# A change to a kernel

A Trainium2 kernel in raw Bass. Each change is traced through the code before it is run; then its result is given, and at the end why.

## The inputs

From the reference program:

~~~python
kernel_name = 'mk_audio_tower_d1_tok_aud1d512_r4_067c72'
~~~

The reference program's inputs, by name, type and shape:

~~~text
x: float32 [32, 40000]
L0_ffn_Wq: float32 [512, 128]
L0_ffn_bq: float32 [512]
L0_ffn_ln_g: float32 [64]
L0_ffn_ln_b: float32 [64]
L0_ffn_keys0: float32 [64, 32]
L0_ffn_keys1: float32 [64, 32]
L0_ffn_expert_down: float32 [4096, 128]
L0_ffn_expert_up: float32 [4096, 128]
~~~

## The kernel

This version passes the check below. Parts that the changes do not touch are left out, as marked.

~~~python
from contextlib import ExitStack
import numpy as np
import concourse.bass as bass
from concourse import mybir
F32 = mybir.dt.float32
BF16 = mybir.dt.bfloat16
I32 = mybir.dt.int32
U32 = mybir.dt.uint32
ALU = mybir.AluOpType
ACT = mybir.ActivationFunctionType
AX = mybir.AxisListType
D = 128
B, LEN = 32, 40000
NF = LEN // D + 1
TAIL = LEN - (NF - 1) * D
PAIRS = B // 2
PT = 2 * NF
NT = 5
START = [0, 128, 256, 384, PT - 128]
NTILES = PAIRS * NT
CH = [(0, 128), (128, 128), (256, NF - 256)]
H, QD, HALF, KEYS, TOP = 8, 64, 32, 64, 16
CAND = [(0, 1, 16, 0), (1, 1, 8, 16), (2, 2, 5, 24), (4, 4, 3, 34), (8, 8, 1, 46)]
NC = 54
NC8 = 38
FOLD = [(slice(34, 38), 0, 12), (slice(38, 42), 0, 8), (slice(42, 46), 0, 4), (slice(50, 54), 0, 4),
        (slice(46, 50), 1, 4), (slice(32, 34), 1, 12)]
NX, NY = 32, 4
NS = 4
NG, NQ = 4, 32
PICKED = -1000.0
SHIFT = 64.0
BASE = 768.0
RSQRT_MAGIC = float(0x5F3759DF)
RING = [0, 1, 0, 1, 2]
F_USES = [
    ["xT0", "hc0", "xnT0", "S00", "S02", "S11", "O0", "hT0", "P00", "P02", "VT0", "P10", "P12", "VT1", "ST1"],
    ["xT1", "hc1", "xnT1", "S01", "S10", "S12", "O1", "hT1", "P01", "P03", "P11", "P13", "VAR", "ST0"],
]
READ = {"VAR": ("stat_full", 1, 1), "ST0": ("stdT_full", 2, 1), "ST1": ("stdT_full", 2, 2)}
# ... lines 41 to 51 left out
def ring_use(k, t):
    return 2 * k + t // 2 if t < NT - 1 else k
def after(eng, sem, value):
    if isinstance(value, int) and value <= 0:
        return
    eng.wait_ge(sem, value)
def exists(k, t, lag):
    return not isinstance(k, int) or 0 <= NT * k + t - lag < NTILES
def build(nc, x, Wq, bq, ln_g, ln_b, keys0, keys1, down, up, ident_d, dct_d, indc_d, sel_d, row8_d, sel3_d, out):
    h2_dram = nc.dram_tensor("h2_scratch", [B * NF, D], F32).ap()
    out_rows = out.rearrange("b f d -> (b f) d")
    ctx = ExitStack()
    with ctx:
        def sb(name, shape, dt=F32):
            return ctx.enter_context(nc.sbuf_tensor(name, shape, dt))
        def pb(name, shape):
            return ctx.enter_context(nc.psum_tensor(name, shape, F32))
        def sem(name):
            return ctx.enter_context(nc.semaphore(name))
# ... lines 71 to 76 left out
        cpick = sb("cpick", [128, 1])
        cquart = sb("cquart", [128, 1])
        cdig = sb("cdig", [128, NS])
        c15 = sb("c15", [128, 80])
        WcT = sb("WcT", [128, 512])
        WK = sb("WK", [128, 1024])
        bKs = sb("bKs", [81, 1024], BF16)
        WB = indc[:, 4, 24:40]
        Bc2 = sb("Bc2", [128, 16])
        C2 = sb("C2", [128, 2])
# ... lines 87 to 93 left out
        kss = sb("kss", [64, 2])
        kxh = sb("kxh", [64, 2])
        ky = sb("ky", [64, 2])
        ka = sb("ka", [64, 2])
        KB = sb("KB", [128, 256])
        DT = sb("DT", [128, 128])
# ... lines 100 to 105 left out
        E = sb("E", [128, 2, 3, NF])
# ... lines 107 to 114 left out
        ss = [sb(f"ss{i}", [128, 6]) for i in (1, 2)]
        sv = [sb(f"sv{i}", [128, 6]) for i in (1, 2)]
        sxh = [sb(f"sxh{i}", [128, 6]) for i in (1, 2)]
        sy = [sb(f"sy{i}", [128, 6]) for i in (1, 2)]
        sa = sb("sa", [128, 40])
        v3 = sb("v3", [128, 40])
        xh3 = sb("xh3", [128, 40])
        y3 = sb("y3", [128, 40])
        std = sb("std", [128, 40])
        sdr = sb("sdr", [128, 40])
# ... lines 125 to 127 left out
        nA = sb("nA", [128, 80])
        nB = sb("nB", [128, 80])
        nC = sb("nC", [128, 80])
        nw = sb("nw", [128, 80])
        n2 = sb("n2", [128, 80])
        xh4 = sb("xh4", [128, 80])
        y4 = sb("y4", [128, 80])
        na = sb("na", [128, 80])
        rn = sb("rn", [128, 80])
        sraw = sb("sraw", [128, 3, 1024])
# ... lines 138 to 161 left out
        WD = sb("WD", [128, 3, 3 * NY, NQ])
        ws = sb("ws", [128, NY, NQ])
        GL = sb("GL", [128, NY, NT, NQ])
        G = sb("G", [128, NY, NQ])
# ... lines 166 to 192 left out
        SC = pb("SC", [128, 1024])
        U = pb("U", [128, 512])
        EB = pb("EB", [128, 512])
        STE = EB[:, 0:256]
        QB = [pb(f"QB{i}", [128, 512]) for i in range(2)]
        FO = QB[1][:, 384:512]
        FB = [pb(f"FB{i}", [128, 512]) for i in range(2)]
        names = """loaded head_loaded xin_zeroed zeroed wqT_full bmean_full wmean_full wcT_full bqc_in_full gbq_full bm_half bqT_full kss_part
            kseed_full knewton kn_full kbT_full dT_full weights_ready x_full xT_copied ss1_full sv1 seed1_full
            newton1 xn_full xnT_copied e_full rden_full h2c_full ss2_full sv2 seed2_full newton2 h2_full
            hid_full hidTn_full sq_full v3_full seed3_full newton3 std_full stdT_full hidT_full
            inner_full gelu_full gl_full hcs_full scores_full sraw_full eb_full
            rn_steps halves_full vs_full cs_full idxf_full ci_full c2_full zexp_full m_full wexp_full zs_full
            rz_full wz_full y_full st_full w1_full rest1_full w2_full rest2_full w3_full his_full lo_full
            beta_full alpha_full bw_full quads_full wd_full ws_steps g_full gd_full fo_full fin_full
            top_chain cand_chain identb_full wgn_psum wgn_full wk_psum wk_full bk_steps bks_psum bks_full
            wb_steps stat_full vt_full std_steps nrm_steps n2_steps seed4_full""".split()
        s = {n: sem(n) for n in names}
        h2_stored = [sem(f"h2_stored{b}") for b in range(2)]
        out_stored = [sem(f"out_stored{i}") for i in range(3)]
        res_full = [sem(f"res_full{i}") for i in range(3)]
        f_full = [sem("f0_full"), sem("f1_full")]
        def f_use(name):
            bank = 0 if name in F_USES[0] else 1
            return bank, F_USES[bank].index(name)
        def f_claim(eng, name, j):
            b, i = f_use(name)
            what, per, at = READ[F_USES[b][i - 1]]
            after(eng, s[what], per * (j if i else j - 1) + at)
            return FB[b]
        def f_wait(eng, name, j):
            b, i = f_use(name)
            eng.wait_ge(f_full[b], len(F_USES[b]) * j + i + 1)
            return FB[b]
# ... lines 227 to 236 left out
            def pair(k, fronts):
                for t in range(NT):
                    for p in range(4):
                        slot(k, t, p)
                        if fronts > 0:
                            front(k + 1, t, p)
                        if fronts > 1 and t == NT - 1 and p >= 2:
                            front(k + 2, -1, p)
# ... lines 245 to 280 left out
            def front(j, t, p):
                if (t, p) == (2, 0):
                    if not isinstance(j, int) or j + 1 < PAIRS:
                        load_x(j + 1)
                if (t, p) in ((2, 1), (2, 2)):
                    b = p - 1
                    row = (2 * j + b) * NF
                    sp.wait_ge(s["h2_full"], 2 * j + b + 1)
                    sp.dma_start(h2_dram[bass.ds(row, 256), :].rearrange("(c p) d -> p c d", c=2),
                                 h2n[:, b, 0:2, :]).then_inc(h2_stored[b], 16)
                    sp.dma_start(h2_dram[bass.ds(row + 256, NF - 256), :],
                                 h2n[0:NF - 256, b, 2, :]).then_inc(h2_stored[b], 16)
# ... lines 293 to 319 left out
            def transposes(name, j, src, rows_done):
                b = int(name[-1])
                bank = f_claim(pe, name, j)
                rows_done()
                for c, (st, n) in enumerate(CH):
                    last = nc.tensor.transpose(bank[:, st:st + n], src[0:n, b, c, 0:D], ident[0:n, 0:n])
                last.then_inc(f_full[f_use(name)[0]], 1)
# ... lines 327 to 395 left out
            def inner(k):
                pe.wait_ge(s["sraw_full"], NT * k + NT)
                for y in range(NY):
                    at = 160 * y if y < 3 else 512
                    for g in range(NG):
                        w = DT[:, y:128:NY]
                        last = mm(SC[32 * g:32 * g + 32, at:at + 160], w, hidT[:, :, NQ * g:NQ * g + NQ], start=True, stop=True)
                last.then_inc(s["inner_full"], 1)
            def scores(k1, t1):
                pe.wait_ge(s["hidT_full"], k1 + 1)
                pe.wait_ge(s["stdT_full"], 2 * k1 + 2)
                after(pe, s["sraw_full"], NT * k1 + t1)
                after(pe, s["gelu_full"], k1)
                for half in range(2):
                    cols = slice(512 * half, 512 * half + 512)
                    mm(SC[:, cols], hidT[:, t1, :], WK[:, cols], start=True, stop=False)
                    last = mm(SC[:, cols], stdT[:, t1, :], bKs[:, cols], start=False, stop=True)
                last.then_inc(s["scores_full"], 1)
            def rows(src, eye, dst, end):
                for a in range(2):
                    last = mm(dst[:, 128 * a:128 * a + 128], src[:, 16 * a:16 * a + 16, :].rearrange("p c h -> p (c h)"),
                              eye[:], start=(a == 0), stop=False, skip_group_check=True)
                for i, (cells, a, row) in enumerate(FOLD):
                    w = H * (cells.stop - cells.start)
                    last = mm(dst[8 * row:8 * row + w, 128 * a:128 * a + 128],
                              src[:, cells, :].rearrange("p c h -> p (c h)"), eye[:], start=False,
                              stop=(end and i == len(FOLD) - 1), skip_group_check=True)
                return last
            def less(buf, i):
                return mm(U[:, 0:256], minusb[:], wp[:, buf, i, :], start=False, stop=(i == 1), skip_group_check=True)
# ... lines 426 to 464 left out
            def late(t, p):
                if (t, p) == (0, 2):
                    pe.wait_ge(s["loaded"], 16 * 17)
                    for c in range(4):
                        last = nc.tensor.transpose(U[:, 128 * c:128 * c + 128], wq_in[:, c, :], ident[:])
                    last.then_inc(s["wqT_full"], 1)
                    nc.tensor.transpose(QB[0][:, 0:128], down_in[:], ident[:]).then_inc(s["dT_full"], 1)
                if (t, p) == (1, 2):
                    pe.wait_ge(s["bqc_in_full"], 1)
                    for c in range(4):
                        last = mm(QB[1][:, c:c + 1], bqB[0:1, 128 * c:128 * c + 128], ident[0:1, 0:1], start=True, stop=True)
                    last.then_inc(s["bqT_full"], 1)
                    pe.wait_ge(s["kn_full"], 4)
                    for i in range(4):
                        last = nc.tensor.transpose(SC[:, 64 * i:64 * i + 64], kp[:, i, :], ident[0:64, 0:64])
                    last.then_inc(s["kbT_full"], 1)
                    pe.wait_ge(s["weights_ready"], 5)
                if (t, p) == (1, 3):
                    for c in range(4):
                        nc.tensor.transpose(U[:, 128 * c:128 * c + 128], WgT[:, 128 * c:128 * c + 128], ident[:])
                    for c in range(4):
                        last = nc.tensor.transpose(EB[:, 9 * c:9 * c + 9], Bm[:, 128 * c:128 * c + 128], ident[0:9, 0:9])
                    last.then_inc(s["wgn_psum"], 1)
                if (t, p) == (2, 0):
                    pe.wait_ge(s["wgn_full"], 1)
                    for c in range(4):
                        mm(SC[:, 256 * c:256 * c + 256], WgN[:, c, :], KB[:], start=True, stop=True)
                    for c in range(4):
                        last = mm(QB[c // 2][0:9, 256 * (c % 2):256 * (c % 2) + 256], BmT[:, c, :], KB[:],
                                  start=True, stop=True)
                    last.then_inc(s["wk_psum"], 1)
                if (t, p) == (2, 3):
                    pe.wait_ge(s["wk_full"], 1)
                    pe.wait_ge(s["bk_steps"], 8)
                    pe.wait_ge(s["identb_full"], 3)
                    for half in range(2):
                        for i in range(3):
                            last = mm(SC[0:81, 512 * half:512 * half + 512], sel3b[:, i, :],
                                      bk[:, i, 512 * half:512 * half + 512], start=(i == 0), stop=(i == 2))
                    last.then_inc(s["bks_psum"], 1)
                if (t, p) == (4, 3):
                    pe.wait_ge(s["bks_full"], 1)
            drive(pe, slot, front, late)
        @block.scalar
        def _(act):
            A = nc.scalar.activation
            def setup():
                act.wait_ge(s["kbT_full"], 1)
                A(KB[:], SC[:, 0:256], ACT.Copy).then_inc(s["weights_ready"], 1)
                act.wait_ge(s["dT_full"], 1)
                A(DT[:], QB[0][:, 0:128], ACT.Copy).then_inc(s["weights_ready"], 1)
                act.wait_ge(s["bqT_full"], 1)
                A(bqc[:], QB[1][:, 0:4], ACT.Copy).then_inc(s["weights_ready"], 1)
                A(identb[:], ident[:], ACT.Copy).then_inc(s["identb_full"], 1)
                A(minusb[:], ident[:], ACT.Copy, scale=-1.0).then_inc(s["identb_full"], 1)
                act.wait_ge(s["weights_ready"], 5)
                act.wait_ge(s["zeroed"], 2)
                A(sel3b[:].rearrange("p j n -> p (j n)"), sel3[:], ACT.Copy).then_inc(s["identb_full"], 1)
            def squares(dst, src, over, b, done):
                for c, (st, n) in enumerate(CH):
                    last = A(over[0:n, b, c, 0:D], src(c, n), ACT.Square, accum_out=dst[0:n, 3 * b + c:3 * b + c + 1])
                last.then_inc(done, 1)
                return last
            def front(j, t, p):
# ... lines 529 to 540 left out
                        n = CH[2][1]
                        A(hcs[0:n, b, 2, :], bank[0:n, 258:387], ACT.Copy).then_inc(s["hcs_full"], 1)
                if (t, p) == (0, 2):
                    act.wait_ge(s["newton1"], 12 * j + 12)
                    act.wait_ge(s["hcs_full"], 2 * j + 2)
                    for b in range(2):
                        for c, (st, n) in enumerate(CH):
                            last = A(xns[0:n, b, c, 0:D], hcs[0:n, b, c, 0:D], ACT.Copy,
                                     scale=sy[0][0:n, 3 * b + c:3 * b + c + 1])
                        last.then_inc(s["xn_full"], 1)
                if (t, p) == (0, 3):
                    for b in range(2):
# ... lines 553 to 561 left out
                if (t, p) == (2, 0):
# ... lines 563 to 565 left out
                    for b in range(2):
                        after(act, h2_stored[b], 32 * j)
                        for c, (st, n) in enumerate(CH):
                            last = A(h2n[0:n, b, c, :], h2c[0:n, b, c, :], ACT.Identity, bias=hcs[0:n, b, c, D:D + 1])
                        last.then_inc(s["h2_full"], 1)
                if (t, p) == (2, 1):
                    act.wait_ge(s["newton2"], 12 * j + 12)
                    for b in range(2):
                        for c, (st, n) in enumerate(CH):
                            last = A(hid[0:n, b, c, :], h2c[0:n, b, c, :], ACT.Copy,
                                     scale=sy[1][0:n, 3 * b + c:3 * b + c + 1])
                        last.then_inc(s["hid_full"], 1)
                if (t, p) == (2, 2):
                    for b in range(2):
# ... lines 580 to 668 left out
            def late(t, p):
                if (t, p) == (1, 3):
                    setup()
                if (t, p) == (2, 0):
                    act.wait_ge(s["wgn_psum"], 1)
                    A(WgN[:].rearrange("p c d -> p (c d)"), U[:], ACT.Copy)
                    A(BmT[:].rearrange("p c h -> p (c h)"), EB[:, 0:36], ACT.Copy).then_inc(s["wgn_full"], 1)
                if (t, p) == (2, 1):
                    act.wait_ge(s["wk_psum"], 1)
                    A(WK[:], SC[:], ACT.Copy).then_inc(s["wk_full"], 1)
                if (t, p) == (3, 1):
                    act.wait_ge(s["bks_psum"], 1)
                    A(bKs[:], SC[0:81, :], ACT.Copy).then_inc(s["bks_full"], 1)
            drive(act, slot, front, late)
        @block.gpsimd
        def _(pool):
            tt = nc.gpsimd.tensor_tensor
            def newton(y, xh, a, c, sem_, base, end=None):
                i = 0
                for r in range(3):
                    for o, p0, p1, op in ((a, y, y, ALU.mult), (a, a, xh, ALU.mult), (a, a, c, ALU.add), (end if end is not None and r == 2 else y, y, a, ALU.mult)):
                        if i:
                            pool.wait_ge(sem_, base + i)
                        tt(o, p0, p1, op).then_inc(sem_, 1)
                        i += 1
            def setup():
                nc.gpsimd.memset(xin[:], 0.0).then_inc(s["xin_zeroed"], 1)
                nc.gpsimd.memset(ss[0][:], 1.0)
                nc.gpsimd.memset(ss[1][:], 1.0)
                nc.gpsimd.memset(c15[:], 1.5)
                nc.gpsimd.memset(one[:], 1.0)
                nc.gpsimd.memset(kp[:], 0.0).then_inc(s["zeroed"], 1)
                nc.gpsimd.memset(xns[:], 1.0)
                nc.gpsimd.memset(stdin[:], 0.0)
                nc.gpsimd.memset(Gd[:], 0.0)
                nc.gpsimd.memset(cneg64[:], -SHIFT)
                nc.gpsimd.memset(cpick[:], PICKED + 1.0)
                for c in range(NS):
                    nc.gpsimd.memset(cdig[:, c:c + 1], BASE - float(NY * NX // NS * c))
                nc.gpsimd.memset(cquart[:], -0.75).then_inc(s["zeroed"], 1)
                pool.wait_ge(s["zeroed"], 2)
                nc.gpsimd.memset(stdin[:, :, 0, :, 8:9], 1.0)
            def late(t, p):
                if (t, p) == (0, 1):
                    pool.wait_ge(s["kseed_full"], 1)
                    newton(ky[:], kxh[:], ka[:], c15[0:64, 0:2], s["knewton"], 0)
            def front(j, t, p):
                if (t, p) == (0, 2):
                    pool.wait_ge(s["seed1_full"], j + 1)
                    newton(sy[0][:], sxh[0][:], sa[:, 0:6], c15[:, 0:6], s["newton1"], 12 * j)
                if (t, p) == (2, 0):
                    pool.wait_ge(s["seed2_full"], j + 1)
                    newton(sy[1][:], sxh[1][:], sa[:, 0:6], c15[:, 0:6], s["newton2"], 12 * j)
                if (t, p) == (3, 3):
                    pool.wait_ge(s["seed3_full"], j + 1)
                    newton(y3[:], xh3[:], sa[:], c15[:, 0:40], s["newton3"], 12 * j)
                    pool.wait_ge(s["newton3"], 12 * j + 12)
                    tt(std[:], v3[:], y3[:], ALU.mult).then_inc(s["std_steps"], 1)
                    def parts(i):
                        return stdin[:, :, i, :, 0:H]
                    def thrice(a):
                        return a.rearrange("p (t h) -> p t h", t=NT).unsqueeze(2).to_broadcast([128, NT, 3, H])
                    by_tile = "p (t h) -> p t h"
                    pool.wait_ge(s["std_steps"], 5 * j + 1)
                    tt(parts(0), thrice(std[:]), thrice(one[:]), ALU.mult).then_inc(s["std_steps"], 1)
                    pool.wait_ge(s["std_steps"], 5 * j + 2)
                    tt(sdr[:].rearrange(by_tile, t=NT), std[:].rearrange(by_tile, t=NT), parts(0)[:, :, 0, :],
                       ALU.subtract).then_inc(s["std_steps"], 1)
                    pool.wait_ge(s["std_steps"], 5 * j + 3)
                    tt(parts(1), thrice(sdr[:]), thrice(one[:]), ALU.mult).then_inc(s["std_steps"], 1)
                    pool.wait_ge(s["std_steps"], 5 * j + 4)
                    tt(sdr[:].rearrange(by_tile, t=NT), sdr[:].rearrange(by_tile, t=NT), parts(1)[:, :, 0, :],
                       ALU.subtract).then_inc(s["std_steps"], 1)
                    pool.wait_ge(s["std_steps"], 5 * j + 5)
                    tt(parts(2), thrice(sdr[:]), thrice(one[:]), ALU.mult).then_inc(s["std_full"], 1)
            def half_norms(j):
                def halves(a):
                    return a.rearrange("p (n a) -> p n a", a=2)
                def both(a):
                    return a.unsqueeze(2).to_broadcast([128, 40, 2])
                tt(halves(nB[:]), halves(nB[:]), both(std[:]), ALU.mult).then_inc(s["nrm_steps"], 1)
                tt(halves(nC[:]), both(v3[:]), C2[:].unsqueeze(1).to_broadcast([128, 40, 2]), ALU.mult
                   ).then_inc(s["nrm_steps"], 1)
                pool.wait_ge(s["nrm_steps"], 4 * j + 2)
                tt(nw[:], nA[:], nC[:], ALU.add).then_inc(s["nrm_steps"], 1)
                pool.wait_ge(s["nrm_steps"], 4 * j + 3)
                tt(n2[:], nw[:], nB[:], ALU.add).then_inc(s["nrm_steps"], 1)
            def cells(dst, v, done):
                halves = v.rearrange("p (h a) r -> p h a r", a=2)
                for i0, ni, nj, off in CAND:
                    by = "p (j i) h -> p h i j" if i0 == 4 else "p (i j) h -> p h i j"
                    o = dst[:, off:off + ni * nj, :].rearrange(by, i=ni)
                    a0 = halves[:, :, 0, i0:i0 + ni].unsqueeze(3).to_broadcast([128, H, ni, nj])
                    a1 = halves[:, :, 1, 0:nj].unsqueeze(2).to_broadcast([128, H, ni, nj])
                    last = tt(o, a0, a1, ALU.add)
                last.then_inc(done, 1)
            def slot(k, t, p):
                n = NT * k + t
                if p == 0 and exists(k, t, 5):
                    pool.wait_ge(s["wd_full"], 4 * (n - 4))
                    wd = WD[:, RING[t], :, :]
                    tt(ws[:], wd[:, 0:NY, :], wd[:, NY:2 * NY, :], ALU.add).then_inc(s["ws_steps"], 1)
                    pool.wait_ge(s["ws_steps"], 2 * (n - 5) + 1)
                    tt(ws[:], ws[:], wd[:, 2 * NY:3 * NY, :], ALU.add).then_inc(s["ws_steps"], 1)
                    pool.wait_ge(s["ws_steps"], 2 * (n - 5) + 2)
                    pool.wait_ge(s["gl_full"], k)
                    tt(G[:], ws[:], GL[:, :, t, :], ALU.mult).then_inc(s["g_full"], 1)
                if p == 0 and t == 1 and exists(k, t, 0):
                    pool.wait_ge(s["seed4_full"], k + 1)
                    newton(y4[:], xh4[:], na[:], c15[:], s["rn_steps"], 12 * k, rn[:])
                if p == 0 and exists(k, t, 1):
                    buf = RING[(t - 1) % NT]
                    pool.wait_ge(s["halves_full"], n)
                    kk, t1 = (k, t - 1) if t else (k - 1, NT - 1)
                    pool.wait_ge(s["rn_steps"], 12 * kk + 12)
                    after(pool, s["cs_full"], n - 1)
                    tt(vs[:], vals[:, buf, :, :], rn[:, 16 * t1:16 * t1 + 16].unsqueeze(2).to_broadcast([128, 16, TOP]), ALU.mult
                       ).then_inc(s["vs_full"], 1)
# ... lines 787 to 817 left out
        @block.vector
        def _(dve):
            V = nc.vector
            def seed(x_, xh, y, done):
                V.tensor_scalar(xh, x_, -0.5, None, ALU.mult)
                V.tensor_scalar(y.bitcast(I32), x_.bitcast(I32), -0.5, RSQRT_MAGIC, ALU.mult, ALU.add).then_inc(done, 1)
            def heads(ap, n=QD):
                return ap.rearrange("p (h q) -> p h q", q=n)
            def setup():
                dve.wait_ge(s["loaded"], 16 * 17)
                dve.wait_ge(s["zeroed"], 1)
                V.tensor_tensor(ksq[:], kin[:], kin[:], ALU.mult).then_inc(s["kss_part"], 1)
                dve.wait_ge(s["kss_part"], 1)
                V.tensor_reduce(kss[:], ksq[:], AX.X, ALU.add).then_inc(s["kss_part"], 1)
                dve.wait_ge(s["kss_part"], 2)
                V.tensor_scalar(kss[:], kss[:], 1e-24, None, ALU.max).then_inc(s["kss_part"], 1)
                dve.wait_ge(s["kss_part"], 3)
                seed(kss[:], kxh[:], ky[:], s["kseed_full"])
                V.tensor_reduce(bmean[:], heads(bqB[:]), AX.X, ALU.add).then_inc(s["bmean_full"], 1)
                dve.wait_ge(s["bmean_full"], 1)
                V.tensor_scalar(bmean[:], bmean[:], 1.0 / QD, None, ALU.mult).then_inc(s["bmean_full"], 1)
                dve.wait_ge(s["bmean_full"], 2)
                V.tensor_tensor(heads(bqB[:]), heads(bqB[:]), bmean[:].unsqueeze(2).to_broadcast([128, H, QD]),
                                ALU.subtract).then_inc(s["bqc_in_full"], 1)
                dve.wait_ge(s["bqc_in_full"], 1)
                V.tensor_tensor(heads(gbq[:]), heads(bqB[:]), gB[:].unsqueeze(1).to_broadcast([128, H, QD]),
                                ALU.mult).then_inc(s["gbq_full"], 1)
                V.tensor_tensor(heads(bm1[:]), heads(sel[:]), bB[0:9, :].unsqueeze(1).to_broadcast([9, H, QD]),
                                ALU.mult)
                dve.wait_ge(s["gbq_full"], 1)
                V.tensor_tensor(Bm[:], row8[:], gbq[0:9, :], ALU.mult).then_inc(s["bm_half"], 1)
                dve.wait_ge(s["bm_half"], 1)
                V.tensor_tensor(Bm[:], Bm[:], bm1[:], ALU.add).then_inc(s["weights_ready"], 1)
                dve.wait_ge(s["wqT_full"], 1)
                V.tensor_reduce(wmean[:], heads(U[:]), AX.X, ALU.add).then_inc(s["wmean_full"], 1)
                dve.wait_ge(s["wmean_full"], 1)
                V.tensor_scalar(wmean[:], wmean[:], 1.0 / QD, None, ALU.mult).then_inc(s["wmean_full"], 1)
                dve.wait_ge(s["wmean_full"], 2)
                V.tensor_tensor(heads(WcT[:]), heads(U[:]), wmean[:].unsqueeze(2).to_broadcast([128, H, QD]),
                                ALU.subtract).then_inc(s["wcT_full"], 1)
                dve.wait_ge(s["wcT_full"], 1)
                V.tensor_tensor(heads(WgT[:]), heads(WcT[:]), gB[:].unsqueeze(1).to_broadcast([128, H, QD]),
                                ALU.mult).then_inc(s["weights_ready"], 1)
                dve.wait_ge(s["knewton"], 12)
                for i in range(4):
                    V.tensor_scalar(kp[:, i, 32 * i:32 * i + 32], kin[:, i % 2, :], ky[:, i % 2:i % 2 + 1], None,
                                    ALU.mult).then_inc(s["kn_full"], 1)
            def row_seed(i, j, done):
                dve.wait_ge((s["ss1_full"], s["ss2_full"])[i], 2 * j + 2)
                V.tensor_scalar(sv[i][:], ss[i][:], 1.0 / D, 1e-5, ALU.mult, ALU.add).then_inc((s["sv1"], s["sv2"])[i], 1)
                dve.wait_ge((s["sv1"], s["sv2"])[i], j + 1)
                seed(sv[i][:], sxh[i][:], sy[i][:], done)
            def front(j, t, p):
                if (t, p) == (0, 1) and j == 0:
                    row_seed(0, j, s["seed1_full"])
                if (t, p) == (1, 3):
                    for b in range(2):
                        bank = f_wait(dve, f"O{b}", j)
                        dve.wait_ge(s["hcs_full"], 2 * j + b + 1)
                        V.reciprocal(rden[:, 3 * b:3 * b + 2], bank[:, 128:258:129])
                        n = CH[2][1]
                        V.reciprocal(rden[0:n, 3 * b + 2:3 * b + 3], bank[0:n, 386:387]).then_inc(s["rden_full"], 1)
                        dve.wait_ge(s["rden_full"], 2 * j + b + 1)
                        for c, (st, n) in enumerate(CH):
                            last = V.scalar_tensor_tensor(out=h2c[0:n, b, c, :], in0=bank[0:n, 129 * c:129 * c + D],
                                                          scalar=rden[0:n, 3 * b + c:3 * b + c + 1], in1=hcs[0:n, b, c, 0:D],
                                                          op0=ALU.mult, op1=ALU.add)
                        last.then_inc(s["h2c_full"], 1)
                if (t, p) == (2, 1):
                    row_seed(1, j, s["seed2_full"])
                if (t, p) == (3, 3):
                    bank = f_wait(dve, "VAR", j)
                    stat = bank[:, 0:40 * NT].rearrange("p (t n) -> p t n", t=NT)
                    V.tensor_scalar(v3[:].rearrange("p (t h) -> p t h", t=NT), stat[:, :, 0:H], 1e-5, None, ALU.add
                                    ).then_inc(s["v3_full"], 1)
                    V.tensor_copy(nA[:].rearrange("p (t n) -> p t n", t=NT), stat[:, :, 8:24])
                    V.tensor_tensor(nB[:].rearrange("p (t n) -> p t n", t=NT), stat[:, :, 24:40],
                                    Bc2[:].unsqueeze(1).to_broadcast([128, NT, 16]), ALU.add).then_inc(s["stat_full"], 1)
                    dve.wait_ge(s["v3_full"], j + 1)
                    seed(v3[:], xh3[:], y3[:], s["seed3_full"])
            def norms(j):
                dve.wait_ge(s["nrm_steps"], 4 * j + 4)
                after(dve, s["rn_steps"], 12 * j)
                V.scalar_tensor_tensor(out=n2[:], in0=nw[:], scalar=1e-7, in1=n2[:], op0=ALU.mult, op1=ALU.max
                                       ).then_inc(s["n2_steps"], 1)
                dve.wait_ge(s["n2_steps"], 2 * j + 1)
                V.scalar_tensor_tensor(out=n2[:].rearrange("p (n a) -> p n a", a=2),
                                       in0=v3[:].unsqueeze(2).to_broadcast([128, 40, 2]), scalar=1e-24,
                                       in1=n2[:].rearrange("p (n a) -> p n a", a=2), op0=ALU.mult, op1=ALU.max
                                       ).then_inc(s["n2_steps"], 1)
                dve.wait_ge(s["n2_steps"], 2 * j + 2)
                seed(n2[:], xh4[:], y4[:], s["seed4_full"])
            def digits(k, t):
                n = NT * k + t
                if exists(k, t, 3):
                    old = RING[(t - 3) % NT]
                    dve.wait_ge(s["his_full"], n - 2)
                    after(dve, s["beta_full"], n - 3)
                    V.scalar_tensor_tensor(out=lo[:], in0=STE, scalar=BASE, in1=hi[:, 0, :], op0=ALU.add, op1=ALU.subtract
                                           ).then_inc(s["lo_full"], 1)
                    after(dve, s["quads_full"], 4 * (n - 4))
                    h8 = hi[:].rearrange("p c (m q) -> p c m q", q=NQ)
                    a8 = alpha[:, old, :, :, :].rearrange("p a (g c x) q -> p c (a g) x q", g=NG, c=NS)
                    for xx in range(NX // NS):
                        last = V.tensor_scalar(a8[:, :, :, xx, :], h8, BASE + float(NY * xx), None, ALU.is_equal)
                    last.then_inc(s["alpha_full"], 1)
                    after(dve, s["bw_full"], n - 4)
                    dve.wait_ge(s["lo_full"], n - 2)
                    for y in range(NY):
                        last = V.tensor_scalar(beta[:, old, y, :], lo[:], y - 1.5, None, ALU.is_equal)
                    last.then_inc(s["beta_full"], 1)
            def slot(k, t, p):
# ... lines 930 to 934 left out
                if exists(k, t, 0) and p in (1, 2):
# ... lines 936 to 945 left out
                    else:
                        for i in range(16):
                            dve.wait_ge(chain, 16 + i + 1)
                            V.max(vals[:, buf, i, 8:16], rest[i]).then_inc(chain, 1)
                        for i in range(16):
                            V.max_index(idx[:, buf, i, 0:8], vals[:, buf, i, 0:8], raw[i]).then_inc(chain, 1)
                        if t == 0:
                            norms(k)
                            if k + 1 < PAIRS:
                                row_seed(0, k + 1, s["seed1_full"])
                        for i in range(16):
                            dve.wait_ge(chain, 32 + i + 1)
                            last = V.max_index(idx[:, buf, i, 8:16], vals[:, buf, i, 8:16], rest[i])
                            last.then_inc(chain if i < 15 else s["halves_full"], 1)
                if p == 2:
                    digits(k, t)
# ... lines 962 to 993 left out
            def late(t, p):
                if (t, p) == (0, 1):
                    setup()
                if (t, p) == (2, 1):
                    step = s["wb_steps"]
                    V.tensor_tensor(heads(tmpb[:]), heads(WgT[:]), bB[:].unsqueeze(1).to_broadcast([128, H, QD]), ALU.mult
                                    ).then_inc(step, 1)
                    dve.wait_ge(step, 1)
                    V.tensor_reduce(WB, heads(tmpb[:], HALF), AX.X, ALU.add).then_inc(step, 1)
                    dve.wait_ge(step, 2)
                    V.tensor_scalar(WB, WB, 2.0, None, ALU.mult).then_inc(step, 1)
                    V.tensor_tensor(heads(tmpb[:]), heads(gbq[:]), bB[:].unsqueeze(1).to_broadcast([128, H, QD]), ALU.mult
                                    ).then_inc(step, 1)
                    dve.wait_ge(step, 4)
                    V.tensor_reduce(Bc2[:], heads(tmpb[:], HALF), AX.X, ALU.add).then_inc(step, 1)
                    dve.wait_ge(step, 5)
                    V.tensor_scalar(Bc2[:], Bc2[:], 2.0, None, ALU.mult)
                    V.tensor_tensor(bsq[:], bB[:], bB[:], ALU.mult).then_inc(step, 1)
                    dve.wait_ge(step, 6)
                    V.tensor_reduce(C2[:], heads(bsq[:], HALF), AX.X, ALU.add).then_inc(step, 1)
                    V.tensor_tensor(gsq[:], gcol[:], gcol[:], ALU.mult).then_inc(step, 1)
                    dve.wait_ge(step, 8)
                    V.tensor_scalar(indc[:, 0:4, 8:24], indc[:, 0:4, 8:24], gsq[:], None, ALU.mult).then_inc(step, 1)
                if (t, p) == (2, 2):
                    step = s["bk_steps"]
                    dve.wait_ge(s["wk_psum"], 1)
                    for half in range(2):
                        cols = slice(512 * half, 512 * half + 512)
                        src = QB[half][0:9, :]
                        V.tensor_copy(bk[:, 0, cols], src).then_inc(step, 1)
                        dve.wait_ge(step, 4 * half + 1)
                        V.tensor_tensor(bkr[:, cols], src, bk[:, 0, cols], ALU.subtract).then_inc(step, 1)
                        dve.wait_ge(step, 4 * half + 2)
                        V.tensor_copy(bk[:, 1, cols], bkr[:, cols]).then_inc(step, 1)
                        dve.wait_ge(step, 4 * half + 3)
                        V.tensor_tensor(bk[:, 2, cols], bkr[:, cols], bk[:, 1, cols], ALU.subtract).then_inc(step, 1)
            drive(dve, slot, front, late)
def constants():
    kk = np.arange(D)[:, None].astype(np.float64)
    tt = np.arange(D)[None, :].astype(np.float64)
# ... lines 1034 to 1055 left out
_INS = ["x", "L0_ffn_Wq", "L0_ffn_bq", "L0_ffn_ln_g", "L0_ffn_ln_b", "L0_ffn_keys0", "L0_ffn_keys1",
        "L0_ffn_expert_down", "L0_ffn_expert_up"]
def kernel(**inputs):
# ... lines 1059 to 1062 left out
    for name, a in [(n, inputs[n]) for n in _INS] + list(constants().items()):
        a = np.ascontiguousarray(a)
        arrays[f"in_{name}"] = a
        args.append(nc.dram_tensor(f"in_{name}", a.shape, mybir.dt.from_np(a.dtype), kind="ExternalInput").ap())
    out = nc.dram_tensor("out_0", (B, NF, D), F32, kind="ExternalOutput").ap()
# ... lines 1068 to 1071 left out
~~~

## The check

Each version is built for the chip and then run in the instruction-level simulator with its race detector on. The run must end, and the outputs must be finite and agree with the reference within bounds. A version can fail by a data race, a semaphore race, a deadlock, NaN or inf, wrong values, a read of memory that it has not written, or a refusal by the build. The simulator fills memory that was never written with NaN and refuses most reads of bytes that still belong to an earlier tile.

## Change 1, to the kernel above

~~~diff
--- before.py
+++ after.py
@@ -4,7 +4,6 @@
 from concourse import mybir
 F32 = mybir.dt.float32
 BF16 = mybir.dt.bfloat16
-I32 = mybir.dt.int32
 U32 = mybir.dt.uint32
 ALU = mybir.AluOpType
 ACT = mybir.ActivationFunctionType
@@ -31,7 +30,6 @@
 PICKED = -1000.0
 SHIFT = 64.0
 BASE = 768.0
-RSQRT_MAGIC = float(0x5F3759DF)
 RING = [0, 1, 0, 1, 2]
 F_USES = [
     ["xT0", "hc0", "xnT0", "S00", "S02", "S11", "O0", "hT0", "P00", "P02", "VT0", "P10", "P12", "VT1", "ST1"],
@@ -77,7 +75,10 @@
         cpick = sb("cpick", [128, 1])
         cquart = sb("cquart", [128, 1])
         cdig = sb("cdig", [128, NS])
-        c15 = sb("c15", [128, 80])
+        c3 = sb("c3", [128, 80])
+        chalf = sb("chalf", [128, 80])
+        cmean = sb("cmean", [128, 6])
+        ceps = sb("ceps", [128, 6])
         WcT = sb("WcT", [128, 512])
         WK = sb("WK", [128, 1024])
         bKs = sb("bKs", [81, 1024], BF16)
@@ -118,6 +119,7 @@
         sy = [sb(f"sy{i}", [128, 6]) for i in (1, 2)]
         sa = sb("sa", [128, 40])
         v3 = sb("v3", [128, 40])
+        u3 = sb("u3", [128, 40])
         xh3 = sb("xh3", [128, 40])
         y3 = sb("y3", [128, 40])
         std = sb("std", [128, 40])
@@ -131,7 +133,6 @@
         nw = sb("nw", [128, 80])
         n2 = sb("n2", [128, 80])
         xh4 = sb("xh4", [128, 80])
-        y4 = sb("y4", [128, 80])
         na = sb("na", [128, 80])
         rn = sb("rn", [128, 80])
         sraw = sb("sraw", [128, 3, 1024])
@@ -198,15 +199,15 @@
         FO = QB[1][:, 384:512]
         FB = [pb(f"FB{i}", [128, 512]) for i in range(2)]
         names = """loaded head_loaded xin_zeroed zeroed wqT_full bmean_full wmean_full wcT_full bqc_in_full gbq_full bm_half bqT_full kss_part
-            kseed_full knewton kn_full kbT_full dT_full weights_ready x_full xT_copied ss1_full sv1 seed1_full
-            newton1 xn_full xnT_copied e_full rden_full h2c_full ss2_full sv2 seed2_full newton2 h2_full
-            hid_full hidTn_full sq_full v3_full seed3_full newton3 std_full stdT_full hidT_full
+            knewton kn_full kbT_full dT_full weights_ready x_full xT_copied ss1_full
+            newton1 xn_full xnT_copied e_full rden_full h2c_full ss2_full newton2 h2_full
+            hid_full hidTn_full sq_full v3_full newton3 std_full stdT_full hidT_full
             inner_full gelu_full gl_full hcs_full scores_full sraw_full eb_full
             rn_steps halves_full vs_full cs_full idxf_full ci_full c2_full zexp_full m_full wexp_full zs_full
             rz_full wz_full y_full st_full w1_full rest1_full w2_full rest2_full w3_full his_full lo_full
             beta_full alpha_full bw_full quads_full wd_full ws_steps g_full gd_full fo_full fin_full
             top_chain cand_chain identb_full wgn_psum wgn_full wk_psum wk_full bk_steps bks_psum bks_full
-            wb_steps stat_full vt_full std_steps nrm_steps n2_steps seed4_full""".split()
+            wb_steps stat_full vt_full std_steps nrm_steps n2_steps """.split()
         s = {n: sem(n) for n in names}
         h2_stored = [sem(f"h2_stored{b}") for b in range(2)]
         out_stored = [sem(f"out_stored{i}") for i in range(3)]
@@ -541,7 +542,7 @@
                         n = CH[2][1]
                         A(hcs[0:n, b, 2, :], bank[0:n, 258:387], ACT.Copy).then_inc(s["hcs_full"], 1)
                 if (t, p) == (0, 2):
-                    act.wait_ge(s["newton1"], 12 * j + 12)
+                    act.wait_ge(s["newton1"], 7 * j + 7)
                     act.wait_ge(s["hcs_full"], 2 * j + 2)
                     for b in range(2):
                         for c, (st, n) in enumerate(CH):
@@ -569,7 +570,7 @@
                             last = A(h2n[0:n, b, c, :], h2c[0:n, b, c, :], ACT.Identity, bias=hcs[0:n, b, c, D:D + 1])
                         last.then_inc(s["h2_full"], 1)
                 if (t, p) == (2, 1):
-                    act.wait_ge(s["newton2"], 12 * j + 12)
+                    act.wait_ge(s["newton2"], 7 * j + 7)
                     for b in range(2):
                         for c, (st, n) in enumerate(CH):
                             last = A(hid[0:n, b, c, :], h2c[0:n, b, c, :], ACT.Copy,
@@ -683,19 +684,32 @@
         @block.gpsimd
         def _(pool):
             tt = nc.gpsimd.tensor_tensor
-            def newton(y, xh, a, c, sem_, base, end=None):
-                i = 0
-                for r in range(3):
-                    for o, p0, p1, op in ((a, y, y, ALU.mult), (a, a, xh, ALU.mult), (a, a, c, ALU.add), (end if end is not None and r == 2 else y, y, a, ALU.mult)):
-                        if i:
-                            pool.wait_ge(sem_, base + i)
-                        tt(o, p0, p1, op).then_inc(sem_, 1)
-                        i += 1
+            def rsqrt(out_, x4, p, a, n, sem_, base):
+                rows_ = out_.shape[0]
+                c_half, c_3 = chalf[0:rows_, 0:n], c3[0:rows_, 0:n]
+                tt(p, x4, c_half, ALU.pow).then_inc(sem_, 1)
+                pool.wait_ge(sem_, base + 1)
+                tt(a, p, p, ALU.mult).then_inc(sem_, 1)
+                pool.wait_ge(sem_, base + 2)
+                tt(a, a, x4, ALU.mult).then_inc(sem_, 1)
+                pool.wait_ge(sem_, base + 3)
+                tt(a, c_3, a, ALU.subtract).then_inc(sem_, 1)
+                pool.wait_ge(sem_, base + 4)
+                tt(out_, p, a, ALU.mult).then_inc(sem_, 1)
+            def row_rsqrt(i, j, sem_):
+                tt(sv[i][:], ss[i][:], cmean[:], ALU.mult).then_inc(sem_, 1)
+                pool.wait_ge(sem_, 7 * j + 1)
+                tt(sv[i][:], sv[i][:], ceps[:], ALU.add).then_inc(sem_, 1)
+                pool.wait_ge(sem_, 7 * j + 2)
+                rsqrt(sy[i][:], sv[i][:], sxh[i][:], sa[:, 0:6], 6, sem_, 7 * j + 2)
             def setup():
                 nc.gpsimd.memset(xin[:], 0.0).then_inc(s["xin_zeroed"], 1)
                 nc.gpsimd.memset(ss[0][:], 1.0)
                 nc.gpsimd.memset(ss[1][:], 1.0)
-                nc.gpsimd.memset(c15[:], 1.5)
+                nc.gpsimd.memset(c3[:], 3.0)
+                nc.gpsimd.memset(chalf[:], -0.5)
+                nc.gpsimd.memset(cmean[:], 4.0 / D)
+                nc.gpsimd.memset(ceps[:], 4e-5)
                 nc.gpsimd.memset(one[:], 1.0)
                 nc.gpsimd.memset(kp[:], 0.0).then_inc(s["zeroed"], 1)
                 nc.gpsimd.memset(xns[:], 1.0)
@@ -710,19 +724,19 @@
                 nc.gpsimd.memset(stdin[:, :, 0, :, 8:9], 1.0)
             def late(t, p):
                 if (t, p) == (0, 1):
-                    pool.wait_ge(s["kseed_full"], 1)
-                    newton(ky[:], kxh[:], ka[:], c15[0:64, 0:2], s["knewton"], 0)
+                    pool.wait_ge(s["kss_part"], 3)
+                    rsqrt(ky[:], kss[:], kxh[:], ka[:], 2, s["knewton"], 0)
             def front(j, t, p):
                 if (t, p) == (0, 2):
-                    pool.wait_ge(s["seed1_full"], j + 1)
-                    newton(sy[0][:], sxh[0][:], sa[:, 0:6], c15[:, 0:6], s["newton1"], 12 * j)
+                    pool.wait_ge(s["ss1_full"], 2 * j + 2)
+                    row_rsqrt(0, j, s["newton1"])
                 if (t, p) == (2, 0):
-                    pool.wait_ge(s["seed2_full"], j + 1)
-                    newton(sy[1][:], sxh[1][:], sa[:, 0:6], c15[:, 0:6], s["newton2"], 12 * j)
+                    pool.wait_ge(s["ss2_full"], 2 * j + 2)
+                    row_rsqrt(1, j, s["newton2"])
                 if (t, p) == (3, 3):
-                    pool.wait_ge(s["seed3_full"], j + 1)
-                    newton(y3[:], xh3[:], sa[:], c15[:, 0:40], s["newton3"], 12 * j)
-                    pool.wait_ge(s["newton3"], 12 * j + 12)
+                    pool.wait_ge(s["v3_full"], j + 1)
+                    rsqrt(y3[:], u3[:], xh3[:], sa[:], 40, s["newton3"], 5 * j)
+                    pool.wait_ge(s["newton3"], 5 * j + 5)
                     tt(std[:], v3[:], y3[:], ALU.mult).then_inc(s["std_steps"], 1)
                     def parts(i):
                         return stdin[:, :, i, :, 0:H]
@@ -774,13 +788,13 @@
                     pool.wait_ge(s["gl_full"], k)
                     tt(G[:], ws[:], GL[:, :, t, :], ALU.mult).then_inc(s["g_full"], 1)
                 if p == 0 and t == 1 and exists(k, t, 0):
-                    pool.wait_ge(s["seed4_full"], k + 1)
-                    newton(y4[:], xh4[:], na[:], c15[:], s["rn_steps"], 12 * k, rn[:])
+                    pool.wait_ge(s["n2_steps"], 2 * k + 2)
+                    rsqrt(rn[:], n2[:], xh4[:], na[:], 80, s["rn_steps"], 5 * k)
                 if p == 0 and exists(k, t, 1):
                     buf = RING[(t - 1) % NT]
                     pool.wait_ge(s["halves_full"], n)
                     kk, t1 = (k, t - 1) if t else (k - 1, NT - 1)
-                    pool.wait_ge(s["rn_steps"], 12 * kk + 12)
+                    pool.wait_ge(s["rn_steps"], 5 * kk + 5)
                     after(pool, s["cs_full"], n - 1)
                     tt(vs[:], vals[:, buf, :, :], rn[:, 16 * t1:16 * t1 + 16].unsqueeze(2).to_broadcast([128, 16, TOP]), ALU.mult
                        ).then_inc(s["vs_full"], 1)
@@ -818,9 +832,6 @@
         @block.vector
         def _(dve):
             V = nc.vector
-            def seed(x_, xh, y, done):
-                V.tensor_scalar(xh, x_, -0.5, None, ALU.mult)
-                V.tensor_scalar(y.bitcast(I32), x_.bitcast(I32), -0.5, RSQRT_MAGIC, ALU.mult, ALU.add).then_inc(done, 1)
             def heads(ap, n=QD):
                 return ap.rearrange("p (h q) -> p h q", q=n)
             def setup():
@@ -830,9 +841,7 @@
                 dve.wait_ge(s["kss_part"], 1)
                 V.tensor_reduce(kss[:], ksq[:], AX.X, ALU.add).then_inc(s["kss_part"], 1)
                 dve.wait_ge(s["kss_part"], 2)
-                V.tensor_scalar(kss[:], kss[:], 1e-24, None, ALU.max).then_inc(s["kss_part"], 1)
-                dve.wait_ge(s["kss_part"], 3)
-                seed(kss[:], kxh[:], ky[:], s["kseed_full"])
+                V.tensor_scalar(kss[:], kss[:], 1e-24, 4.0, ALU.max, ALU.mult).then_inc(s["kss_part"], 1)
                 V.tensor_reduce(bmean[:], heads(bqB[:]), AX.X, ALU.add).then_inc(s["bmean_full"], 1)
                 dve.wait_ge(s["bmean_full"], 1)
                 V.tensor_scalar(bmean[:], bmean[:], 1.0 / QD, None, ALU.mult).then_inc(s["bmean_full"], 1)
@@ -858,18 +867,11 @@
                 dve.wait_ge(s["wcT_full"], 1)
                 V.tensor_tensor(heads(WgT[:]), heads(WcT[:]), gB[:].unsqueeze(1).to_broadcast([128, H, QD]),
                                 ALU.mult).then_inc(s["weights_ready"], 1)
-                dve.wait_ge(s["knewton"], 12)
+                dve.wait_ge(s["knewton"], 5)
                 for i in range(4):
                     V.tensor_scalar(kp[:, i, 32 * i:32 * i + 32], kin[:, i % 2, :], ky[:, i % 2:i % 2 + 1], None,
                                     ALU.mult).then_inc(s["kn_full"], 1)
-            def row_seed(i, j, done):
-                dve.wait_ge((s["ss1_full"], s["ss2_full"])[i], 2 * j + 2)
-                V.tensor_scalar(sv[i][:], ss[i][:], 1.0 / D, 1e-5, ALU.mult, ALU.add).then_inc((s["sv1"], s["sv2"])[i], 1)
-                dve.wait_ge((s["sv1"], s["sv2"])[i], j + 1)
-                seed(sv[i][:], sxh[i][:], sy[i][:], done)
             def front(j, t, p):
-                if (t, p) == (0, 1) and j == 0:
-                    row_seed(0, j, s["seed1_full"])
                 if (t, p) == (1, 3):
                     for b in range(2):
                         bank = f_wait(dve, f"O{b}", j)
@@ -883,30 +885,25 @@
                                                           scalar=rden[0:n, 3 * b + c:3 * b + c + 1], in1=hcs[0:n, b, c, 0:D],
                                                           op0=ALU.mult, op1=ALU.add)
                         last.then_inc(s["h2c_full"], 1)
-                if (t, p) == (2, 1):
-                    row_seed(1, j, s["seed2_full"])
                 if (t, p) == (3, 3):
                     bank = f_wait(dve, "VAR", j)
                     stat = bank[:, 0:40 * NT].rearrange("p (t n) -> p t n", t=NT)
+                    V.tensor_scalar(u3[:].rearrange("p (t h) -> p t h", t=NT), stat[:, :, 0:H], 4.0, 4e-5, ALU.mult, ALU.add)
                     V.tensor_scalar(v3[:].rearrange("p (t h) -> p t h", t=NT), stat[:, :, 0:H], 1e-5, None, ALU.add
                                     ).then_inc(s["v3_full"], 1)
-                    V.tensor_copy(nA[:].rearrange("p (t n) -> p t n", t=NT), stat[:, :, 8:24])
+                    V.tensor_scalar(nA[:].rearrange("p (t n) -> p t n", t=NT), stat[:, :, 8:24], 4.0, None, ALU.mult)
                     V.tensor_tensor(nB[:].rearrange("p (t n) -> p t n", t=NT), stat[:, :, 24:40],
                                     Bc2[:].unsqueeze(1).to_broadcast([128, NT, 16]), ALU.add).then_inc(s["stat_full"], 1)
-                    dve.wait_ge(s["v3_full"], j + 1)
-                    seed(v3[:], xh3[:], y3[:], s["seed3_full"])
             def norms(j):
                 dve.wait_ge(s["nrm_steps"], 4 * j + 4)
-                after(dve, s["rn_steps"], 12 * j)
+                after(dve, s["rn_steps"], 5 * j)
                 V.scalar_tensor_tensor(out=n2[:], in0=nw[:], scalar=1e-7, in1=n2[:], op0=ALU.mult, op1=ALU.max
                                        ).then_inc(s["n2_steps"], 1)
                 dve.wait_ge(s["n2_steps"], 2 * j + 1)
                 V.scalar_tensor_tensor(out=n2[:].rearrange("p (n a) -> p n a", a=2),
-                                       in0=v3[:].unsqueeze(2).to_broadcast([128, 40, 2]), scalar=1e-24,
+                                       in0=v3[:].unsqueeze(2).to_broadcast([128, 40, 2]), scalar=4e-24,
                                        in1=n2[:].rearrange("p (n a) -> p n a", a=2), op0=ALU.mult, op1=ALU.max
                                        ).then_inc(s["n2_steps"], 1)
-                dve.wait_ge(s["n2_steps"], 2 * j + 2)
-                seed(n2[:], xh4[:], y4[:], s["seed4_full"])
             def digits(k, t):
                 n = NT * k + t
                 if exists(k, t, 3):
@@ -951,8 +948,6 @@
                             V.max_index(idx[:, buf, i, 0:8], vals[:, buf, i, 0:8], raw[i]).then_inc(chain, 1)
                         if t == 0:
                             norms(k)
-                            if k + 1 < PAIRS:
-                                row_seed(0, k + 1, s["seed1_full"])
                         for i in range(16):
                             dve.wait_ge(chain, 32 + i + 1)
                             last = V.max_index(idx[:, buf, i, 8:16], vals[:, buf, i, 8:16], rest[i])
@@ -1001,16 +996,18 @@
                     dve.wait_ge(step, 1)
                     V.tensor_reduce(WB, heads(tmpb[:], HALF), AX.X, ALU.add).then_inc(step, 1)
                     dve.wait_ge(step, 2)
-                    V.tensor_scalar(WB, WB, 2.0, None, ALU.mult).then_inc(step, 1)
+                    V.tensor_scalar(WB, WB, 8.0, None, ALU.mult).then_inc(step, 1)
                     V.tensor_tensor(heads(tmpb[:]), heads(gbq[:]), bB[:].unsqueeze(1).to_broadcast([128, H, QD]), ALU.mult
                                     ).then_inc(step, 1)
                     dve.wait_ge(step, 4)
                     V.tensor_reduce(Bc2[:], heads(tmpb[:], HALF), AX.X, ALU.add).then_inc(step, 1)
                     dve.wait_ge(step, 5)
-                    V.tensor_scalar(Bc2[:], Bc2[:], 2.0, None, ALU.mult)
+                    V.tensor_scalar(Bc2[:], Bc2[:], 8.0, None, ALU.mult)
                     V.tensor_tensor(bsq[:], bB[:], bB[:], ALU.mult).then_inc(step, 1)
                     dve.wait_ge(step, 6)
                     V.tensor_reduce(C2[:], heads(bsq[:], HALF), AX.X, ALU.add).then_inc(step, 1)
+                    dve.wait_ge(step, 7)
+                    V.tensor_scalar(C2[:], C2[:], 4.0, None, ALU.mult)
                     V.tensor_tensor(gsq[:], gcol[:], gcol[:], ALU.mult).then_inc(step, 1)
                     dve.wait_ge(step, 8)
                     V.tensor_scalar(indc[:, 0:4, 8:24], indc[:, 0:4, 8:24], gsq[:], None, ALU.mult).then_inc(step, 1)
~~~

### Trace

1. Hunks, in order.
   - `I32` and `RSQRT_MAGIC` go.
   - `c15` becomes `c3`, `chalf` [128,80], `cmean`, `ceps` [128,6]. `u3` [128,40] is added and `y4` goes.
   - Semaphores `kseed_full`, `sv1`, `seed1_full`, `sv2`, `seed2_full`, `seed3_full`, `seed4_full` go.
   - ScalarE waits on `newton1` and `newton2` move from 12 to 7 steps a pair.
   - Pool: `newton` becomes `rsqrt` (5 increments) and `row_rsqrt` (7). New memsets are added, and new waits on `kss_part`, `ss1_full`, `ss2_full`, `v3_full` and `n2_steps`. `rn_steps` becomes 5 a pair.
   - VectorE: `seed` and `row_seed` go. `kss`, `nA`, `WB`, `Bc2` and `C2` gain a factor of 4, `u3` is written, and `norms` uses 5 and 4e-24.

2. Arithmetic of `rsqrt`. With x4 = 4x, `p` = x4^-0.5 = 0.5/√x. Then `a` = p² = 1/(4x), `a*x4` = 1, `c_3 - a` = 2 and `p*a` = 1/√x. The operand order of `tt(a, c_3, a, ALU.subtract)` gives 3 − a, as needed. The step also acts as one Newton correction, so a slightly inexact pow is repaired.

3. Does every caller pass 4x?
   - `row_rsqrt`: ss·4/D + 4e-5 = 4(ss/D + 1e-5).
   - `kss`: max(·,1e-24)·4.
   - `u3` = 4·stat + 4e-5, while `v3` stays unscaled for `std = v3*y3`.
   - `n2`: `nA` is times 4 at the PSUM read. `nB` is the 24:40 columns (through `WB`, 2→8) plus `Bc2` (2→8). `nC` = v3·C2 with `C2` times 4. So all three terms are scaled by 4. The floor 1e-7·nw scales with `nw`, and 4e-24·v3 matches.

   The scaling is consistent.

4. Counts for `newton1`. At j=0, the mult gives 1, wait 1; the add gives 2, wait 2; `rsqrt` base 2: pow gives 3, wait 3; then 4, wait 4; 5, wait 5; 6, wait 6; out gives 7. At j=15 the base is 105 and the end 112; ScalarE waits 7·15+7 = 112. `newton3`: 5j+5. `knewton`: 5, matching `dve.wait_ge(s["knewton"], 5)`. `rn_steps`: 5k+5 against `5 * kk + 5`. Each has a single incrementing engine.

5. `wb_steps` counts: tmpb 1, WB reduce 2, WB·8 3, tmpb 4, Bc2 reduce 5, bsq 6, C2 reduce 7, gsq 8, indc 9. The new `dve.wait_ge(step, 7)` puts the C2 reduce before the in-place times 4, as the Trainium skill's VectorE page requires for a same-engine read after write. The scale carries no increment itself, but gsq behind it in the strict FIFO brings 8. `Bc2` has the same shape before bsq.

6. Who writes the new names before reading? `c3`, `chalf`, `cmean` and `ceps` are Pool memsets before the `zeroed` increments. Setup then has `pool.wait_ge(s["zeroed"], 2)`, raised by a later Pool memset; each core takes its instructions in order, so the constants are down. The same wait covers the rows of `ss` that ScalarE never fills for the short chunk. `u3` precedes `v3_full`'s carrier on the VectorE FIFO, and Pool waits `v3_full` j+1.

7. Reuse of `sa`, `sxh`, `sv`: does pair j+1 overwrite them too early? `newton1` of j ends in 7j+7, which ScalarE awaits before `xns`. Everything up to `ss2_full` follows from that, and Pool awaits `ss2_full` 2j+2 before `newton2` touches `sa`. Pool awaits `newton3` 5j+5 before `std`, so the next pair's `newton1` is clear. `ss[0]` is rewritten by ScalarE after its `newton1` wait, and `ss[1]` after `newton2`. `sy` is rewritten after `ss1_full` of j+1, raised by ScalarE behind its earlier reads of `sy`.

8. `n2`, `xh4`, `rn`: `norms` waits `nrm_steps` 4j+4 and `rn_steps` 5j, so the previous `rsqrt` has finished reading `n2`. Pool waits `n2_steps` 2k+2, raised by the second maximum. Previously `seed4_full` carried that; the new count is equivalent.

9. What did the removed waits carry? `seed3_full` was raised after the `nA` copy and the `nB` add, so the old Pool wait on it also ordered Pool behind `nA` and `nB`. The new wait is `v3_full`, raised before both. Is `half_norms`, whose first line is `tt(halves(nB[:]), halves(nB[:]), both(std[:]), ALU.mult)`, still ordered behind the add?
   - Its body has no wait before that read; its call site is among the lines left out of Pool's `slot`.
   - For k ≥ 1, if the call follows the wait `halves_full` n at (k,0,0), that count 5k includes tile (k−1,4). VectorE does that tile after `front(k,3,3)`, so it is ordered.
   - For k = 0 `exists(0,0,1)` is false and that wait is absent. There a wait on `stat_full` at the call would close it; it exists as a name and is raised by the `nB` add itself. Whether the call has it is not printed, so this stays open.

10. `C2` at `half_norms`: it is written in `late` (2,1), ahead of (3,3) on the VectorE FIFO if `drive` keeps that order (left out), so the `v3_full` wait would suffice for it. v3's next write at front(j+1,3,3) lies behind `norms(j)`, which waited on `nrm_steps`; the Pool reads of `v3`, `u3` and `nA` are then over.

11. Deadlock? Pool's front (0,2) waits on ScalarE's squares directly instead of through VectorE, and (2,0) likewise. The edges are a subset of the old paths. VectorE now waits on less.

12. Legality: `ALU.pow` in a Pool `tensor_tensor`, float32, all in SBUF. The Trainium skill does not say which ALU ops Pool takes. Bases are positive: `ss` rows start at 1.0 and are squared sums, eps is added, `n2` is floored by 4e-24·v3, and `kss` by 4e-24. So pow yields no NaN. Shapes agree, with `chalf[0:64, 0:2]` for the keys. SBUF grows by roughly 200 bytes a partition; the total cannot be formed.

13. Weighing: arithmetic, counts and reuse close. The riskiest access is Pool's read of `nB` and `nA`, formerly behind `seed3_full`. On printed lines it is closed for later pairs by `halves_full` if the call comes after it; for the first it depends on an unseen wait such as `stat_full`. The second risk is pow on Pool. No certain fault follows from the printed lines, so a pass is forecast, with a data race as the main alternative.

Verdict before the run: it passes the check (chance of passing: 62 in 100).

### Result

The version failed with a data race.

~~~text
RaceCondition: Single-core race (core 0)
READ(nB) without proper synchronization with prior op WRITE(nB) which is DVE instruction #51, but this READ is only synchronized with DVE instructions through #49.
Prior Instruction I-22367 : DVE TensorTensor out=[dt.float32@nB_set:[[80, 128], [1, 80]]] in=[dt.float32@FB1_set+24:[[512, 128], [40, 5], [1, 16]], dt.float32@Bc2_set:[[16, 128], [0, 5], [1, 16]]] op=AluOpType.add  update:S[stat_full]++1
Current Instruction I-18240 :  PL TensorTensor out=[dt.float32@nB_set:[[80, 128], [1, 80]]] in=[dt.float32@nB_set:[[80, 128], [1, 80]], dt.float32@std_set:[[40, 128], [1, 40], [0, 2]]] op=AluOpType.mult  update:S[nrm_steps]++1
~~~

## Trying a fix

Step 9 found this fault. The unsynchronized write is DVE #51, the `nB` add that raises `stat_full`; Pool's `half_norms` read, raising `nrm_steps`, is covered only through #49, likely the `v3_full` carrier. The repair must wait for `stat_full` at `j + 1`, which also covers the earlier `nA` write.

~~~diff
--- before.py
+++ after.py
@@ -761,4 +761,5 @@
                 def both(a):
                     return a.unsqueeze(2).to_broadcast([128, 40, 2])
+                pool.wait_ge(s["stat_full"], j + 1)
                 tt(halves(nB[:]), halves(nB[:]), both(std[:]), ALU.mult).then_inc(s["nrm_steps"], 1)
                 tt(halves(nC[:]), both(v3[:]), C2[:].unsqueeze(1).to_broadcast([128, 40, 2]), ALU.mult
~~~

The `nB` add raises `stat_full` once a pair, so `j + 1` holds Pool until `nB` and the `nA` write ahead of it on VectorE are done. VectorE reaches that add without needing this pair's `half_norms`, so no cycle appears. Pool had already passed its first `pow` steps when the message came. What remains is a hidden race in the left-out lines or a numerical difference from the new scaling, and both look unlikely. Chance of passing: 87 in 100.

The patched version passed the check.

The run confirms that one wait in `half_norms` removes the race and exposes no second one; the patched version was not run on a chip. It cures the fault, since Pool now waits for the increment of the `nB` add itself. It gives up no sound overlap, since the multiply behind the new wait itself reads `nB`, and every part of the change stays. The call of `half_norms` is in left-out lines, but the wait stands in the printed body and so holds wherever the call is.

## Why change 1 failed

The rule that decides the case is on the Trainium skill's architecture page: engines have their own instruction streams and synchronize only through semaphores. An increment on a compute instruction vouches for that instruction and the compute ahead of it on that engine, not for instructions issued after it.

Before the change, `pool.wait_ge(s["seed3_full"], j + 1)` protected these lines, because the increment came in `seed`, issued after the `nA` copy and the `nB` add. A chip has the same missing order, though the Pool steps between give VectorE time; not run.

The trace in hindsight. Step 9 found the place: "The new wait is `v3_full`, raised before both." It then left the first pair open, supposing that a `stat_full` wait might stand at the call of `half_norms`, and step 13 turned that open question into a forecast of a pass. Nothing printed supported that. The passing kernel needed no such wait, since `seed3_full` covered both writes, and the change's diff adds none. The printed body of `half_norms` opens straight with the `nB` multiply. With an ordering edge removed and no printed replacement, the race should have ranked first.

The printed VectorE instructions up to the `nB` add of the first pair come to 51 (18 in `setup`, 10 in `front` (1,3), 11 and 8 in `late`, then 4), so the message likely falls on the very pair left open.

Step 11 called the remaining edges a subset of the old ones and counted that only as safety against deadlock; a lost edge is also where a race starts. The arithmetic and counts in steps 2 to 5 hold on a recount. The worry about `ALU.pow` on Pool is answered by the patched version, which keeps it and passes.

To carry over. When a wait is moved from a later semaphore to an earlier one of the same producer, list every read and write that the later increment covered and the earlier one does not.
